# A change to a kernel

A Trainium2 kernel in raw Bass for eight cores. Each change is traced through the code before it is run; then its result is given, and at the end why.

## The inputs

From the reference program:

~~~python
kernel_name = 'mk_seq_preln_d1_jaxref_1024_773b11'
def setup_inputs(seed: int = 0):
    np.random.seed(seed)
    _w = jnp.asarray
    def _L0_attn_setup():
        import jax, jax.numpy as jnp
        import numpy as np
        key = jax.random.key(seed)
        ks = jax.random.split(key, 5)
        B, T, D = (4, 4096, 1024)
        x = jax.random.normal(ks[0], (B, T, D), dtype=jnp.float32)
        Wqkv = jax.random.normal(ks[1], (D, 3 * D), dtype=jnp.float32) * D ** (-0.5)
        bqkv = jax.random.normal(ks[2], (3 * D,), dtype=jnp.float32) * 0.02
        Wout = jax.random.normal(ks[3], (D, D), dtype=jnp.float32) * D ** (-0.5)
        bout = jax.random.normal(ks[4], (D,), dtype=jnp.float32) * 0.02
        return {'x': x, 'Wqkv': Wqkv, 'bqkv': bqkv, 'Wout': Wout, 'bout': bout}
    _L0_attn_in = _L0_attn_setup()
    def _L0_ffn_setup():
        import jax, jax.numpy as jnp
        import numpy as np
        LN_EPS = 1e-05
        def layer_norm(x, g, b):
            mu = jnp.mean(x, axis=-1, keepdims=True)
            var = jnp.mean(jnp.square(x - mu), axis=-1, keepdims=True)
            return (x - mu) * jax.lax.rsqrt(var + LN_EPS) * g + b
        def ternary_quant(w):
            scale = 1.0 / jnp.clip(jnp.mean(jnp.abs(w)), 1e-05)
            wq = jnp.clip(jnp.round(w * scale), -1.0, 1.0) / scale
            return w + jax.lax.stop_gradient(wq - w)
        key = jax.random.key(seed)
        ks = jax.random.split(key, 3)
        dim, hidden = (1024, 4096)
        B, S = (8, 1024)
        x = jax.random.normal(ks[0], (B, S, dim), dtype=jnp.float32)
        w1 = jax.random.normal(ks[1], (hidden, dim), dtype=jnp.float32) * 0.02
        w2 = jax.random.normal(ks[2], (dim, hidden), dtype=jnp.float32) * 0.02
        return {'x': x, 'ln1_g': jnp.ones((dim,), jnp.float32), 'ln1_b': jnp.zeros((dim,), jnp.float32), 'w1': w1, 'b1': jnp.zeros((hidden,), jnp.float32), 'ln2_g': jnp.ones((hidden,), jnp.float32), 'ln2_b': jnp.zeros((hidden,), jnp.float32), 'w2': w2, 'b2': jnp.zeros((dim,), jnp.float32)}
    _L0_ffn_in = _L0_ffn_setup()
    _d = {
        "L0_attn_x": _L0_attn_in["x"],
        "L0_attn_Wqkv": _L0_attn_in["Wqkv"],
        "L0_attn_bqkv": _L0_attn_in["bqkv"],
        "L0_attn_Wout": _L0_attn_in["Wout"],
        "L0_attn_bout": _L0_attn_in["bout"],
        "L0_ffn_ln1_g": _L0_ffn_in["ln1_g"],
        "L0_ffn_ln1_b": _L0_ffn_in["ln1_b"],
        "L0_ffn_w1": _L0_ffn_in["w1"],
        "L0_ffn_b1": _L0_ffn_in["b1"],
        "L0_ffn_ln2_g": _L0_ffn_in["ln2_g"],
        "L0_ffn_ln2_b": _L0_ffn_in["ln2_b"],
        "L0_ffn_w2": _L0_ffn_in["w2"],
        "L0_ffn_b2": _L0_ffn_in["b2"],
    }
    _x0 = _d["L0_attn_x"]
    _d["L0_attn_x"] = jax.random.normal(jax.random.fold_in(jax.random.key(seed), 1), (8, 4096, 1024), dtype=_x0.dtype)
    del _x0
    return _d
~~~

## The kernel

This version passes the check below. Parts that the changes do not touch are left out, as marked.

~~~python
import numpy as np
import ml_dtypes
from contextlib import ExitStack
from itertools import islice
import concourse.bass as bass
import concourse.mybir as mybir
from concourse.bass_utils import run_bass_kernel_spmd
F32 = mybir.dt.float32
BF16 = mybir.dt.bfloat16
FP8 = mybir.dt.float8e4
I8 = mybir.dt.int8
AF = mybir.ActivationFunctionType
ALU = mybir.AluOpType
AX = mybir.AxisListType
D = 1024
H = 4096
E3 = 3 * D
EPS = 1e-5
C_BQ = 0
C_G1 = 8
C_B1L = 16
C_B1F = 24
C_G2 = 56
C_B2L = 88
N_COLS = 120
NQ1 = 20
NK = 3
class Sem:
    def __init__(self, nc, es, name):
        self.h = es.enter_context(nc.semaphore(name))
        self.name = name
        self.n = 0
    def inc(self, inst, k=1):
        inst.then_inc(self.h, k)
        self.n += k
        return inst
def build_program(T):
    NT = T // 128
    NG = NT // 4
    nc = bass.Bass("TRN2", target_bir_lowering=False)
    x_d = nc.dram_tensor("x", [T, D], F32, kind="ExternalInput").ap()
    wqkv_d = nc.dram_tensor("wqkv", [D, E3], F32, kind="ExternalInput").ap()
    wout_d = nc.dram_tensor("wout", [D, D], F32, kind="ExternalInput").ap()
    w1t_d = nc.dram_tensor("w1t", [D, H], F32, kind="ExternalInput").ap()
    w2t_d = nc.dram_tensor("w2t", [H, D], F32, kind="ExternalInput").ap()
    cols_d = nc.dram_tensor("cols", [128, N_COLS], F32, kind="ExternalInput").ap()
    bkv_d = nc.dram_tensor("bkv", [1, 2 * D], F32, kind="ExternalInput").ap()
    bout_d = nc.dram_tensor("bout", [1, D], F32, kind="ExternalInput").ap()
    b2_d = nc.dram_tensor("b2", [1, D], F32, kind="ExternalInput").ap()
    out_d = nc.dram_tensor("out", [T, D], F32, kind="ExternalOutput").ap()
    x2_d = nc.dram_tensor("x2scr", [T, D], F32, kind="Internal").ap()
    zs_d = nc.dram_tensor("zscr", [4 * 128, 8 * 512], BF16, kind="Internal").ap()
# ... lines 53 to 58 left out
    def sb(name, shape, dtype):
        return es.enter_context(nc.sbuf_tensor(name, shape, dtype))
    with nc.sbuf_tensor("z1T", [128, 8 * T], BF16) as z1T:
        pass
    with nc.sbuf_tensor("hold_z", [128, 4 * T], F32) as hold_z:
# ... lines 64 to 72 left out
    onesf = sb("onesf", [128, 128], F32)
    cols = sb("cols_sb", [128, N_COLS], F32)
    gb4 = sb("gb4", [128, 128], BF16)
    cst = sb("cst", [128, 4], F32)
# ... lines 77 to 84 left out
    def sbA(name, shape, dtype):
        return esA.enter_context(nc.sbuf_tensor(name, shape, dtype))
# ... lines 87 to 90 left out
    with nc.sbuf_tensor("kb4", [128, 4 * D], F32) as kb4:
        pass
    wq = sbA("wq", [128, 8 * D], BF16)
    with nc.sbuf_tensor("hold_o", [128, 3 * D], F32) as hold_o:
# ... lines 95 to 98 left out
    with nc.sbuf_tensor("brow", [1, 2 * D], F32) as brow:
        pass
    wst = sbA("wst", [128, 4 * 1024], F32)
# ... lines 102 to 107 left out
    def sbB(name, shape, dtype):
        return esB.enter_context(nc.sbuf_tensor(name, shape, dtype))
# ... lines 110 to 123 left out
    def sbC(name, shape, dtype):
        return esC.enter_context(nc.sbuf_tensor(name, shape, dtype))
# ... lines 126 to 141 left out
    tps = p1.enter_context(nc.psum_tensor("tps", [128, D], BF16))
    mis = p1.enter_context(nc.psum_tensor("mis", [128, 512], F32))
    kvps = [p1.enter_context(nc.psum_tensor(f"kvps{i}", [128, D], F32)) for i in range(3)]
    p1.close()
    p2 = ExitStack()
    q0ps = p2.enter_context(nc.psum_tensor("q0ps", [128, 512], F32))
    p2.enter_context(nc.psum_tensor("pad_mis2", [128, 512], F32))
    q1ps = p2.enter_context(nc.psum_tensor("q1ps", [128, 512], F32))
    zps = p2.enter_context(nc.psum_tensor("zps", [128, 1024], BF16))
    patt = [p2.enter_context(nc.psum_tensor(f"patt{i}", [128, D], F32)) for i in range(2)]
# ... lines 152 to 154 left out
    y1p0 = p3.enter_context(nc.psum_tensor("y1p0", [128, 512], F32))
    p3.enter_context(nc.psum_tensor("pad_mis3", [128, 512], F32))
    y1p1 = p3.enter_context(nc.psum_tensor("y1p1", [128, 512], F32))
    y2x = p3.enter_context(nc.psum_tensor("y2x", [128, 512], F32))
    y2p = [p3.enter_context(nc.psum_tensor(f"y2p{i}", [128, D], F32)) for i in range(2)]
    p3.close()
    y1p = [y1p0, y1p1]
    def S(name):
        return Sem(nc, es, name)
    xl = [S(f"xl{i}") for i in range(4)]
    wl = [S(f"wl{i}") for i in range(4)]
# ... lines 166 to 169 left out
    kwl = [S(f"kwl{i}") for i in range(8)]
    vwl = [S(f"vwl{i}") for i in range(8)]
    wql = S("wql"); wol = [S(f"wol{i}") for i in range(2)]
    idl = S("idl"); coll = S("coll"); bkl = S("bkl"); bkm = S("bkm"); bkd = S("bkd"); boutl = S("boutl")
    b2l = S("b2l"); sell = S("sell")
    cini = S("cini"); gbd = S("gbd")
    bnd = S("bnd"); lsd = S("lsd"); h1d = S("h1d"); tpd = S("tpd"); hev = S("hev")
    kvm = S("kvm"); kve = S("kve"); knd = S("knd"); pd = S("pd"); acd = S("acd")
    wca = S("wca"); mrd = S("mrd"); mmm = S("mmm"); msc = S("msc"); q1d = S("q1d")
    kvf = S("kvf"); q0e = S("q0e"); wsd = S("wsd")
    qmm = S("qmm"); qrd = S("qrd"); nad = S("nad"); qnm = S("qnm"); qns = S("qns")
# ... lines 181 to 190 left out
             + [hold_z[:, (12 + q) * D:(13 + q) * D] for q in range(4)])
    NHELD = len(holds)
    held_at = {NQ1 - NHELD + q: holds[q] for q in range(NHELD)}
    held = list(held_at)
    rounds = held[7:9] + held[:4] + held[9:] + held[4:7]
    wseq = ([("m1", i) for i in range(32) if i not in held_at] + [("m1", i) for i in held]
            + [("m2", i) for i in range(12)])
    m2s = iter(range(12, 32))
    q1s = iter(range(NQ1 - NHELD))
    for k in range(NHELD):
        wseq += [("h1", rounds[k])] + [("m2", i) for i in islice(m2s, 2)]
        if k % 2 == 1:
            wseq.append(("q1", next(q1s)))
    wseq += [("m2", i) for i in m2s] + [("q1", i) for i in q1s]
    NW = len(wseq)
    wstep = [min(NK + i // 3, NT - 1) for i in range(NW)]
    of_step = [[i for i in range(NW) if wstep[i] == j] for j in range(NT)]
    wload = [i for i in range(NW) if wseq[i][0] != "h1"]
    load_of = {i: n for n, i in enumerate(wload)}
    ring_of = {}
    for i in wload:
        if not (wseq[i][0] == "m1" and wseq[i][1] in held_at):
            ring_of[i] = len(ring_of) % 4
    round_seq = [i for i, w in enumerate(wseq) if w[0] in ("q1", "h1")]
    round_no = {i: n for n, i in enumerate(round_seq)}
    round_pos = {w[1]: i for i, w in enumerate(wseq) if w[0] in ("q1", "h1")}
    m1_last = max(i for i, w in enumerate(wseq) if w[0] == "m1")
    m2_last = max(i for i, w in enumerate(wseq) if w[0] == "m2")
    STEP_M1 = wstep[m1_last] + 1
    STEP_M2 = wstep[m2_last] + 1
    assert sorted(round_pos) == list(range(NQ1)) and sum(w[0] == "m2" for w in wseq) == 32
    assert wstep[round_seq[0]] >= STEP_M1 + 3 and STEP_M2 + 1 < NT
    def held_done(*buffers):
        return max(round_pos[held[b]] for b in buffers) + 1
    N1H = 2 * (32 - NQ1)
    NH = N1H + 2 * 32
    halves = [list(range(3 * t, min(3 * t + 3, NH))) for t in range(NT)]
    assert 3 * (NT - 2) >= NH
    def w1_src(i):
        c, qd = i // 4, i % 4
        return w1t_d[c * 128:(c + 1) * 128, qd * 1024:(qd + 1) * 1024]
    def w2_src(r):
        return w2t_d[r * 128:(r + 1) * 128, :]
    def w1_dst(i):
        c, qd = i // 4, i % 4
        return w1q[:, c * H + qd * 1024:c * H + (qd + 1) * 1024]
    def wslot(s):
        return wst[:, s * 1024:(s + 1) * 1024]
    def w2slot(h):
        return wst2[:, (h % 3) * 512:(h % 3 + 1) * 512]
    def half_src(h):
        if h < N1H:
            i, hh = NQ1 + h // 2, h % 2
            return w1_src(i)[:, hh * 512:(hh + 1) * 512]
        r, hh = (h - N1H) // 2, h % 2
        return w2_src(r)[:, hh * 512:(hh + 1) * 512]
    def half_dst(h):
        if h < N1H:
            i, hh = NQ1 + h // 2, h % 2
            return w1_dst(i)[:, hh * 512:(hh + 1) * 512]
        k = h - N1H
        return w2blk(k // 2, k % 2)
    def xslot(n):
        return xr[:, (n % 4) * D:(n % 4 + 1) * D]
    def x2slot(t):
        return x2r[:, (t % 4) * D:(t % 4 + 1) * D]
    def rows(dram, t):
        return dram[t * 128:(t + 1) * 128, :]
    def qblock(s, e, i):
        r, k = (e // 2, i) if s % 2 == 0 else (i, e // 2)
        o = r * 1024 + (e % 2) * 512 + k * 128
        return qT[:, o:o + 128]
    def qchunk(s, e):
        q4 = qT[:, :].rearrange("p (r k) -> p r k", r=4)
        if s % 2 == 0:
            return q4[:, e // 2, (e % 2) * 512:(e % 2 + 1) * 512]
        o = (e % 2) * 512 + (e // 2) * 128
        return q4[:, :, o:o + 128]
    def qpsum(s, e):
        if s == 0 and 2 <= e < 6:
            return patt[(e - 2) // 2][:, (e % 2) * 512:(e % 2 + 1) * 512]
        return qps[e % 2][:, :]
# ... lines 273 to 275 left out
    def kbuf(j):
        return kb4[:, j * D:(j + 1) * D] if j < NK else kb[:, :]
    def vbuf(j):
        return kb4[:, 3 * D:4 * D] if j == 1 else vb[:, :]
    def zslot(g):
        return g if g < 4 else 2 + g % 2
    def zgroup(slot):
        return z1T[:, slot * 4096:(slot + 1) * 4096]
    def ztile(n):
        zg = zgroup(n // 4).rearrange("p (c t) -> p c t", c=8)
        return zg[:, :, (n % 4) * 128:(n % 4 + 1) * 128]
    def zblock(n, c):
        o = (n // 4) * 4096 + c * 512 + (n % 4) * 128
        return z1T[:, o:o + 128]
    def zmoving(slot, c):
        return z1T[:, slot * 4096 + c * 512:slot * 4096 + (c + 1) * 512]
    def w2blk(r, hh):
        o = hh * 16384 + r * 512
        return w2q[:, o:o + 512]
    def hq(j, i):
        return h4T[:, :].rearrange("p (r t) -> p r t", r=32)[
            :, 16 * j:16 * j + 16, 256 * i:256 * i + 256]
    def s3d(st):
        return st[:, :].rearrange("p (r t) -> p r t", r=16)
    def left(p, r, u):
        o = u * 128
        if p in (1, 2):
            o += ((p - 1) * 16 + r) * 512
            return h4T[:, o:o + 128]
        if p in (4, 7):
            o += 256 + ((16 if p == 4 else 0) + r) * 512
            return h4T[:, o:o + 128]
        st = {3: s4t, 5: s1t, 6: s2t}[p]
        return st[:, r * 256 + o:r * 256 + o + 128]
    def right(p, r):
        if p == 1:
            return w2blk(r, 0)
        if p == 2:
            return w2blk(16 + r, 0)
        if p == 3:
            return w2blk(16 + r, 1)
        tw = {4: t4w, 5: t1w, 6: t2w, 7: t3w}[p]
        return tw[:, r * 512:(r + 1) * 512]
    def pbank(p, u):
        if p in (1, 6, 7):
            return y2p[0][:, u * 512:(u + 1) * 512]
        if p in (2, 5, 3):
            return y2p[1][:, u * 512:(u + 1) * 512]
        return y1p1[:, :] if u else y2x[:, :]
    pseq = [(p, u) for p in (1, 2, 4, 6, 5, 7, 3) for u in range(2)]
    reads = {(1, 0): [(0, 0)], (1, 1): [(1, 0)], (2, 0): [(0, 0)], (2, 1): [(1, 0)],
# ... lines 327 to 329 left out
    def y2_done(g):
        return 0 if g < 0 else 4 + 14 * g
    def rd_of(g, p, u):
        return 14 * (g - 1) + pseq.index((p, u)) + 1
    def out_order(g):
        return [4 * g + i for i in ((0, 1, 2, 3) if g == 0 else (2, 3, 0, 1))]
    stores = [t for g in range(NG) for t in out_order(g)]
    with es, nc.Block() as block:
        @block.sync
        def _(sy):
            def load_x(n):
                xl[n % 4].inc(sy.dma_start(out=xslot(n), in_=rows(x_d, n % NT)), 16)
            def store_z(g):
                sy.wait_ge(zev.h, 4 * g + 4)
                zst[g - 4].inc(sy.dma_start(out=zs_d[(g - 4) * 128:(g - 3) * 128, :],
                                            in_=zgroup(g)), 16)
            load_x(0)
            load_x(1)
            load_x(2)
            sy.wait_ge(kwl[6].h, 16)
            load_x(3)
            for j in range(NT):
                sy.wait_ge(h1d.h, j + 1)
                if j < 4:
                    sy.wait_ge((vwl[1], vwl[3], vwl[5], vwl[7])[j].h, 16)
                load_x(j + 4)
            for t in range(NT - 4):
                sy.wait_ge(x2s[t % 4].h, 16 * (t // 4 + 1))
                sy.wait_ge(z1d.h, t + 1)
                load_x(NT + t + 4)
                if t % 4 == 1 and 4 <= t // 4 - 1 < 7:
                    store_z(t // 4 - 1)
            for k in range(4):
                sy.wait_ge(x2s[k].h, 16 * (NT // 4))
            sy.wait_ge(z1d.h, NT)
            for t in range(4):
                x2l[t].inc(sy.dma_start(out=x2slot(t), in_=rows(x2_d, t)), 16)
            sy.wait_ge(zpm.h, NT)
            sell.inc(sy.dma_start(out=selb[:, :], in_=sel_d.ap()), 16)
            b2l.inc(sy.dma_start(out=beta2b[:, :], in_=b2_d.broadcast_to([128, D])), 16)
            store_z(6)
            store_z(7)
            for k, t in enumerate(stores):
                sy.wait_ge(od.h, k + 1)
                ost[t % 4].inc(sy.dma_start(out=rows(out_d, t), in_=x2slot(t)), 16)
                if t + 4 < NT:
                    sy.wait_ge(ost[t % 4].h, 16 * (t // 4 + 1))
                    x2l[t % 4].inc(sy.dma_start(out=x2slot(t), in_=rows(x2_d, t + 4)), 16)
                g = k // 4
                if k % 4 == 3 and 1 <= g < 5:
                    sy.wait_ge(y1d.h, 32 * (g + 2))
                    sy.wait_ge(zst[g - 1].h, 16)
                    zld[g - 1].inc(sy.dma_start(out=zgroup(zslot(g + 3)),
                                                in_=zs_d[(g - 1) * 128:g * 128, :]), 16)
            for k in range(4):
                sy.wait_ge(ost[k].h, 16 * (NT // 4))
        @block.gpsimd
        def _(gp):
            for c in range(8):
                kwl[c].inc(gp.dma_start(out=wkv[:, c * 2 * D:c * 2 * D + D],
                                        in_=wqkv_d[c * 128:(c + 1) * 128, D:2 * D]), 16)
            for c in range(8):
                vwl[c].inc(gp.dma_start(out=wkv[:, c * 2 * D + D:(c + 1) * 2 * D],
                                        in_=wqkv_d[c * 128:(c + 1) * 128, 2 * D:3 * D]), 16)
            acd.inc(gp.memset(acc[:, :], 0.0))
            def accumulate(u):
                gp.wait_ge(pd.h, u + 1)
                gp.wait_ge(acd.h, u + 1)
                acd.inc(gp.tensor_tensor(out=acc[:, :], in0=acc[:, :], in1=vbuf(u),
                                         op=ALU.add))
            for j in range(NT):
                if j >= 1:
                    accumulate(j - 1)
                if j == 24:
                    gp.wait_ge(wca.h, held_done(0, 1, 2, 3))
                    for c in range(8):
                        wql.inc(gp.dma_start(out=wq[:, c * D:(c + 1) * D],
                                             in_=wqkv_d[c * 128:(c + 1) * 128, 0:D]), 16)
                if j == 30:
                    gp.wait_ge(wca.h, held_done(4, 5, 6))
                    for c in range(6):
                        wol[0].inc(gp.dma_start(out=wout[:, c * D:(c + 1) * D],
                                                in_=wout_d[c * 128:(c + 1) * 128, :]), 16)
            accumulate(NT - 1)
            gp.wait_ge(acd.h, NT + 1)
            for c in range(6, 8):
                wol[1].inc(gp.dma_start(out=wout[:, c * D:(c + 1) * D],
                                        in_=wout_d[c * 128:(c + 1) * 128, :]), 16)
            def xb(t):
                n = NT + t
                if t == 0:
                    gp.wait_ge(boutl.h, 16)
                gp.wait_ge(xl[n % 4].h, 16 * (n // 4 + 1))
                xbd.inc(gp.tensor_tensor(out=xslot(n), in0=xslot(n), in1=boutb[:, :],
                                         op=ALU.add))
            def norm_add(s, e):
                gp.wait_ge(qrd.h, 8 * s + e + 1)
                b = sq[:, (e % 2) * 512:(e % 2 + 1) * 512]
                if e == 0:
                    if s >= 1:
                        gp.wait_ge(qnm.h, s)
                    nad.inc(gp.tensor_copy(out=nacc[:, :], in_=b))
                else:
                    gp.wait_ge(nad.h, 8 * s + e)
                    nad.inc(gp.tensor_tensor(out=nacc[:, :], in0=nacc[:, :], in1=b,
                                             op=ALU.add))
            for e in range(4):
# ... lines 437 to 447 left out
            for g in range(NG):
                for m in range(32):
                    k = 32 * g + m
                    gp.wait_ge(sqd.h, k + 1)
                    a = accq[:, (g % 2) * 512:(g % 2 + 1) * 512]
                    b = sqb[:, (m % 2) * 512:(m % 2 + 1) * 512]
                    if m == 0:
                        if g >= 2:
                            gp.wait_ge(smm.h, g - 1)
                        aqd.inc(gp.tensor_copy(out=a, in_=b))
                    else:
                        gp.wait_ge(aqd.h, k)
                        aqd.inc(gp.tensor_tensor(out=a, in0=a, in1=b, op=ALU.add))
                if g == 0:
                    gp.wait_ge(cbd.h, 2)
                for t in range(4) if g == 0 else ():
                    gp.wait_ge(x2l[t % 4].h, 16 * (t // 4 + 1))
                    xb2.inc(gp.tensor_tensor(out=x2slot(t), in0=x2slot(t),
                                             in1=beta2b[:, :], op=ALU.add))
        @block.scalar
        def _(sc):
            idl.inc(sc.dma_start(out=identb[:, :], in_=ident_d.ap()), 16)
            bkl.inc(sc.dma_start(out=brow[:, :], in_=bkv_d), 16)
            coll.inc(sc.dma_start(out=cols[:, :], in_=cols_d), 16)
            def ln_std(n, tile_scale, tile_bias):
                st = stA[:, (n % 4) * 16:(n % 4 + 1) * 16]
                sc.wait_ge(bnd.h, n + 1)
                lsd.inc(sc.activation(out=st[:, 14:15], in_=st[:, 13:14], func=AF.Sqrt,
                                      scale=tile_scale, bias=tile_bias))
            def wplace(i):
                return wslot(ring_of[i]) if i in ring_of else held_at[wseq[i][1]]
            def load_w(n):
                i = wload[n]
                kind, ch = wseq[i]
                src = w2_src(ch) if kind == "m2" else w1_src(ch)
                if kind == "m1" and ch == held[0]:
                    sc.wait_ge(pd.h, NK)
                    sc.wait_ge(acd.h, 3)
                wl[n % 4].inc(sc.dma_start(out=wplace(i), in_=src), 16)
            def consume(i):
                kind, ch = wseq[i]
                if kind != "h1":
                    n = load_of[i]
                    sc.wait_ge(wl[n % 4].h, 16 * (n // 4 + 1))
                if kind in ("q1", "h1"):
                    r = round_no[i]
                    if r == 0:
                        sc.wait_ge(msc.h, 1)
                    if r >= 2:
                        sc.wait_ge(q1d.h, r - 1)
                    wca.inc(sc.activation(out=r8[:, (r % 2) * 1024:(r % 2 + 1) * 1024],
                                          in_=held_at[ch] if kind == "h1" else wplace(i),
                                          func=AF.Identity,
                                          scale=mc[:, 1:2], bias=cst[:, 2:3]))
                else:
                    col = ch if kind == "m1" else 32 + ch
                    junk = wplace(i)
                    if i not in ring_of:
                        junk = jk[:, :]
                        sc.drain()
                    wca.inc(sc.activation(out=junk, in_=wplace(i), func=AF.Abs,
                                          accum_out=wpart[:, col:col + 1]))
                    if i not in ring_of:
                        sc.drain()
                if kind != "h1" and n >= 1 and n + 3 < len(wload):
                    sc.wait_ge(wca.h, wload[n - 1] + 1)
                    load_w(n + 3)
            def h1_norm(n):
                st = stA[:, (n % 4) * 16:(n % 4 + 1) * 16]
                sc.wait_ge(rsd.h, n + 1)
                if n >= 2:
                    sc.wait_ge(tpd.h, n - 1)
                h1d.inc(sc.activation(out=h1[:, (n % 2) * D:(n % 2 + 1) * D], in_=xslot(n),
                                      func=AF.Identity, scale=st[:, 15:16],
                                      bias=st[:, 13:14]))
            def k_norm(j):
                ks = kst[:, (j % 4) * 3:(j % 4 + 1) * 3]
                sc.wait_ge(kve.h, kv_pos[j, 0] + 1)
                sc.activation(out=jk[:, :], in_=kbuf(j), func=AF.Square,
                              accum_out=ks[:, 0:1])
                sc.drain()
                knd.inc(sc.activation(out=ks[:, 1:2], in_=ks[:, 0:1], func=AF.Sqrt))
            def bias_evac(v):
                sc.wait_ge(bkm.h, 1)
                bkd.inc(sc.activation(out=bkvb[:, v * D:(v + 1) * D], in_=kvps[v + 1][:, :],
                                      func=AF.Identity, bias=cst[:, 2:3]))
            sc.wait_ge(cini.h, 1)
            for n in range(3):
                ln_std(n, 1.0, cst[:, 0:1])
                h1_norm(n)
                if n < 2:
                    bias_evac(n)
            for u in range(NK):
                k_norm(u)
            for n in range(3, 5):
                ln_std(n, 1.0, cst[:, 0:1])
                h1_norm(n)
            sc.wait_ge(vwl[6].h, 16)
            for n in range(4):
                load_w(n)
            ln_std(5, 1.0, cst[:, 0:1])
            h1_norm(5)
            for j in range(NK, NT):
                if j + 3 < NT:
                    ln_std(j + 3, 1.0, cst[:, 0:1])
                k_norm(j)
                if j + 3 < NT:
                    h1_norm(j + 3)
                for i in of_step[j]:
                    consume(i)
            def load_w2(h):
                w2l[h % 3].inc(sc.dma_start(out=w2slot(h), in_=half_src(h)), 16)
            def round2(h):
                sc.wait_ge(w2l[h % 3].h, 16 * (h // 3 + 1))
                if h == N1H:
                    sc.wait_ge(msc.h, 2)
                if h >= 2:
                    sc.wait_ge(q2d.h, h - 1)
                k = 1 if h < N1H else 3
                r2d.inc(sc.activation(out=r82[:, (h % 2) * 512:(h % 2 + 1) * 512],
                                      in_=w2slot(h), func=AF.Identity,
                                      scale=mc[:, k:k + 1], bias=cst[:, 2:3]))
                if h >= 1 and h + 2 < NH:
                    sc.wait_ge(r2d.h, h)
                    load_w2(h + 2)
            def q_chunk(s, e):
# ... lines 574 to 578 left out
                if s >= 1:
                    sc.wait_ge(atm.h, 4 * (s - 1) + e // 2 + 1)
                    sc.activation(out=qchunk(s, e), in_=src, func=AF.Identity,
                                  bias=cols[:, C_BQ + e:C_BQ + e + 1])
                else:
                    sc.wait_ge(q0e.h, e + 1)
                if s >= 1 or e >= 2:
# ... lines 586 to 589 left out
            def z1_norm(t):
                st = stA[:, (t % 4) * 16:(t % 4 + 1) * 16]
                sc.wait_ge(rsd.h, NT + t + 1)
                if t == 0:
                    sc.wait_ge(knd.h, NT)
                if t >= 2:
                    sc.wait_ge(zpm.h, t - 1)
                z1d.inc(sc.activation(out=z1[:, (t % 2) * D:(t % 2 + 1) * D],
                                      in_=xslot(NT + t), func=AF.Identity,
                                      scale=st[:, 15:16], bias=st[:, 13:14]))
            def store_x2(t):
                x2s[t % 4].inc(sc.dma_start(out=rows(x2_d, t), in_=xslot(NT + t)), 16)
            sc.wait_ge(wca.h, NW)
            sc.wait_ge(q1d.h, NQ1)
            boutl.inc(sc.dma_start(out=boutb[:, :], in_=bout_d.broadcast_to([128, D])), 16)
# ... lines 605 to 633 left out
            def square(k):
                m = k % 32
                sc.wait_ge(gld.h, k + 1)
                if k >= 2:
                    sc.wait_ge(aqd.h, k - 1)
                sqd.inc(sc.activation(out=sqb[:, (m % 2) * 512:(m % 2 + 1) * 512],
                                      in_=h4r[:, (m % 4) * 512:(m % 4 + 1) * 512],
                                      func=AF.Square))
            def gelu(k):
                m = k % 32
                sc.wait_ge(y1d.h, k + 1)
                if k >= 4:
                    sc.wait_ge(asd.h, k - 3)
                gld.inc(sc.activation(out=h4r[:, (m % 4) * 512:(m % 4 + 1) * 512],
                                      in_=y1p[m % 2][:, :], func=AF.Gelu,
                                      scale=mc[:, 0:1],
                                      bias=cols[:, C_B1F + m:C_B1F + m + 1]))
# ... lines 651 to 655 left out
            for g in range(NG):
# ... lines 657 to 666 left out
                if g + 1 < NG:
                    sc.drain()
                    sc.activation(out=kst[:, 0:1], in_=cst[:, 2:3], func=AF.Gelu,
                                  bias=cst[:, 2:3])
        @block.tensor
        def _(te):
            def transposes(j):
                te.wait_ge(h1d.h, j + 1)
                if j >= 1:
                    te.wait_ge(hev.h, j)
                hs = h1[:, (j % 2) * D:(j % 2 + 1) * D]
                for c in range(8):
                    mm = te.transpose(out=tps[:, c * 128:(c + 1) * 128],
                                      in_=hs[:, c * 128:(c + 1) * 128],
                                      identity=identb[:, :])
                tpd.inc(mm)
            def kv_part(j, v, c):
                ps = kvps[kv_pos[j, v] % 3]
                for hh in range(2):
                    w0 = c * 2 * D + v * D + hh * 512
                    mm = te.matmul(out=ps[:, hh * 512:(hh + 1) * 512],
                                   lhsT=zblock(j, c),
                                   rhs=wkv[:, w0:w0 + 512],
                                   start=(c == 0), stop=(c == 7))
                return mm
            def kv_mm(j, v):
                if v == 0:
                    te.wait_ge(hev.h, j + 1)
                te.wait_ge(kve.h, kv_pos[j, v] - 2)
                for c in range(8):
                    mm = kv_part(j, v, c)
                kvm.inc(mm)
            def scale_sums(w):
                te.wait_ge(mrd.h, w + 1)
                mmm.inc(te.matmul(out=mis[:, w:w + 1], lhsT=onesf[:, :], rhs=mc[:, 8 + w:9 + w],
                                  start=True, stop=True))
            te.wait_ge(bkl.h, 16)
            te.wait_ge(cini.h, 1)
            for k in range(4):
                mm = te.matmul(out=kvps[1 + k // 2][:, (k % 2) * 512:(k % 2 + 1) * 512],
                               lhsT=onesf[0:1, :], rhs=brow[0:1, k * 512:(k + 1) * 512],
                               start=True, stop=True)
            bkm.inc(mm)
            te.wait_ge(idl.h, 16)
            for u in range(NK):
                transposes(u)
                te.wait_ge(hev.h, u + 1)
                if u >= 1:
                    te.wait_ge(bkd.h, u)
                for c in range(2):
                    te.wait_ge(kwl[c].h, 16)
                    kv_part(u, 0, c)
            for c in range(2, 8):
                te.wait_ge(kwl[c].h, 16)
                for u in range(NK):
                    mm = kv_part(u, 0, c)
                    if c == 7:
                        kvm.inc(mm)
            for c in range(8):
                te.wait_ge(vwl[c].h, 16)
                for u in range(NK):
                    if c == 0:
                        te.wait_ge(kve.h, u + 1)
                    mm = kv_part(u, 1, c)
                    if c == 7:
                        kvm.inc(mm)
                if c in (3, 6):
                    transposes(NK + c // 6)
            for j in range(NK, NT):
                kv_mm(j, 0)
                if j + 2 < NT:
                    transposes(j + 2)
                if j == STEP_M1 + 1:
                    scale_sums(0)
                if j == STEP_M2 + 1:
                    scale_sums(1)
                kv_mm(j, 1)
            def q_mm(s, e):
                k = 8 * s + e
                if k == 0:
                    te.wait_ge(wql.h, 16 * 8)
                if k == 1:
                    te.wait_ge(kve.h, 2 * NT)
# ... lines 750 to 772 left out
            def z_transposes(t):
                te.wait_ge(z1d.h, t + 1)
                if t >= 1:
                    te.wait_ge(zev.h, t)
                zs = z1[:, (t % 2) * D:(t % 2 + 1) * D]
                for c in range(8):
                    mm = te.transpose(out=zps[:, c * 128:(c + 1) * 128],
                                      in_=zs[:, c * 128:(c + 1) * 128],
                                      identity=identb[:, :])
                zpm.inc(mm)
            def query_norms(s):
                te.wait_ge(nad.h, 8 * s + 8)
                for k in range(4):
                    mm = te.matmul(out=mis[:, 16 + k:17 + k],
                                   lhsT=nacc[:, k * 128:(k + 1) * 128],
                                   rhs=onesf[:, 0:1], start=True, stop=True)
                qnm.inc(mm)
# ... lines 790 to 853 left out
            def product(g, p, u):
                if p == 1:
                    if g == 1:
                        te.wait_ge(od.h, 4)
                    else:
                        te.wait_ge(y2r.h, rd_of(g - 1, 7, u))
                    te.wait_ge(h4d.h, 32 * g + 16)
                elif p == 2:
                    if g >= 2:
                        te.wait_ge(y2r.h, rd_of(g - 1, 3, u))
                    te.wait_ge(h4d.h, 32 * g + 32)
                elif p == 4 and u == 0:
                    te.wait_ge(asd.h, 32 * g + 32)
                elif p in (6, 7, 5, 3):
                    before = {6: 1, 7: 6, 5: 2, 3: 5}[p]
                    te.wait_ge(ssd.h, 4 * (g - 1) + {5: 1, 6: 2, 7: 3, 3: 4}[p])
                    te.wait_ge(y2r.h, rd_of(g, before, u))
                if g == 1 and p in (4, 6, 5, 7):
                    te.wait_ge(td.h, {5: 1, 7: 2, 6: 3, 4: 4}[p])
                for r in range(16):
                    mm = te.matmul(out=pbank(p, u), lhsT=left(p, r, u), rhs=right(p, r),
                                   start=(r == 0 and p in (1, 2, 4, 5)),
                                   stop=(r == 15), skip_group_check=True)
                y2d.inc(mm)
            def statistics(g):
                te.wait_ge(aqd.h, 32 * g + 32)
                te.wait_ge(asd.h, 32 * g + 32)
                for i in range(4):
                    te.matmul(out=mis[:, 24 + i:25 + i],
                              lhsT=accs[:, (g % 2) * 512 + i * 128:(g % 2) * 512 + (i + 1) * 128],
                              rhs=onesf[:, 0:1], start=True, stop=True)
                    mm = te.matmul(out=mis[:, 28 + i:29 + i],
                                   lhsT=accq[:, (g % 2) * 512 + i * 128:(g % 2) * 512 + (i + 1) * 128],
                                   rhs=onesf[:, 0:1], start=True, stop=True)
                smm.inc(mm)
# ... lines 889 to 929 left out
        def _(dv):
# ... lines 931 to 935 left out
            def stats(n):
                st = stA[:, (n % 4) * 16:(n % 4 + 1) * 16]
                xs = xslot(n)
                dv.bn_stats(out=st[:, 0:6], in_=xs[:, 0:512])
                dv.bn_stats(out=st[:, 6:12], in_=xs[:, 512:1024])
                dv.drain()
                bnd.inc(dv.bn_aggr(out=st[:, 12:14], in_=st[:, 0:12]))
            def rstd(n):
                st = stA[:, (n % 4) * 16:(n % 4 + 1) * 16]
                dv.wait_ge(lsd.h, n + 1)
                dv.reciprocal(out=st[:, 15:16], in_=st[:, 14:15])
                dv.drain()
                rsd.inc(dv.scalar_tensor_tensor(out=st[:, 13:14], in0=st[:, 12:13],
                                                scalar=-1.0, in1=st[:, 15:16],
                                                op0=ALU.mult, op1=ALU.mult))
            def stats_a1(n):
                dv.wait_ge(xl[n % 4].h, 16 * (n // 4 + 1))
                stats(n)
            def clip1(q):
                i = round_pos[q]
                r = round_no[i]
                dv.wait_ge(wca.h, i + 1)
                q1d.inc(dv.tensor_scalar(out=w1_dst(q),
                                         in0=r8[:, (r % 2) * 1024:(r % 2 + 1) * 1024],
                                         scalar1=1.0, scalar2=-1.0, op0=ALU.min,
                                         op1=ALU.max, saturate=False))
            def evac_t(n):
                dv.wait_ge(tpd.h, n + 1)
                if n == 24:
                    dv.wait_ge(wca.h, held_done(7, 8))
                if n == 28:
                    dv.wait_ge(wca.h, held_done(9, 10))
                hev.inc(dv.tensor_copy(out=ztile(n),
                                       in_=tps[:, :].rearrange("p (c t) -> p c t", c=8)))
            def evac_k(j):
                idx = kv_pos[j, 0]
                dv.wait_ge(kvm.h, idx + 1)
                if j == 0:
                    dv.wait_ge(bkd.h, 1)
                if j > NK:
                    dv.wait_ge(knd.h, j)
                    dv.wait_ge(pd.h, j)
                kve.inc(dv.tensor_tensor(out=kbuf(j), in0=kvps[idx % 3][:, :],
                                         in1=bkvb[:, 0:D], op=ALU.add))
            def evac_v(j):
                idx = kv_pos[j, 1]
                dv.wait_ge(kvm.h, idx + 1)
                if j == 0:
                    dv.wait_ge(bkd.h, 2)
                if j >= 2:
                    dv.wait_ge(acd.h, (j if j == 2 else j + 1))
                kve.inc(dv.tensor_tensor(out=vbuf(j), in0=kvps[idx % 3][:, :],
                                         in1=bkvb[:, D:2 * D], op=ALU.add))
            def product(j):
                ks = kst[:, (j % 4) * 3:(j % 4 + 1) * 3]
                dv.wait_ge(knd.h, j + 1)
                dv.reciprocal(out=ks[:, 2:3], in_=ks[:, 1:2])
                dv.drain()
                pd.inc(dv.scalar_tensor_tensor(out=vbuf(j), in0=kbuf(j),
                                               scalar=ks[:, 2:3], in1=vbuf(j),
                                               op0=ALU.mult, op1=ALU.mult))
            def means(j):
                for w, at, last in ((0, STEP_M1, m1_last), (1, STEP_M2, m2_last)):
                    if j == at:
                        dv.wait_ge(wca.h, last + 1)
                        mrd.inc(dv.reduce_sum(out=mc[:, 8 + w:9 + w],
                                              in_=wpart[:, 32 * w:32 * w + 32], axis=AX.X))
                    if j == at + 2 or (j == NT and at + 2 == NT):
                        dv.wait_ge(mmm.h, w + 1)
                        dv.tensor_scalar(out=mc[:, 2 * w:2 * w + 1], in0=mis[:, w:w + 1],
                                         scalar1=1.0 / (H * D), scalar2=EPS,
                                         op0=ALU.mult, op1=ALU.max)
                        dv.drain()
                        msc.inc(dv.reciprocal(out=mc[:, 2 * w + 1:2 * w + 2],
                                              in_=mc[:, 2 * w:2 * w + 1]))
                        dv.drain()
            for n in range(3):
                stats_a1(n)
                rstd(n)
                evac_t(n)
            for u in range(NK):
                evac_k(u)
            for n in range(3, 5):
                stats_a1(n)
                rstd(n)
                evac_t(n)
            evac_v(0)
            product(0)
            evac_v(1)
            product(1)
            stats_a1(5)
            evac_v(2)
            product(2)
            rstd(5)
            for j in range(NK, NT):
                if j > NK:
                    evac_v(j - 1)
                    product(j - 1)
                if j + 3 < NT:
                    stats_a1(j + 3)
                evac_k(j)
                if j + 3 < NT:
                    rstd(j + 3)
                if j + 2 < NT:
                    evac_t(j + 2)
                for i in of_step[j - 1]:
                    if i in round_no:
                        clip1(wseq[i][1])
                means(j)
                if j == 4:
# ... lines 1046 to 1055 left out
            product(NT - 1)
            for i in of_step[NT - 1]:
                if i in round_no:
                    clip1(wseq[i][1])
            means(NT)
            def clip2(h):
                dv.wait_ge(r2d.h, h + 1)
                if h == N1H:
                    dv.wait_ge(kvm.h, 2 * NT)
                q2d.inc(dv.tensor_scalar(out=half_dst(h),
                                         in0=r82[:, (h % 2) * 512:(h % 2 + 1) * 512],
                                         scalar1=1.0, scalar2=-1.0, op0=ALU.min,
                                         op1=ALU.max, saturate=False))
            def z_evac(t):
                dv.wait_ge(zpm.h, t + 1)
                for c in range(8):
                    last = dv.tensor_scalar(
                        out=zblock(t, c),
                        in0=zps[:, c * 128:(c + 1) * 128],
                        scalar1=cols[:, C_G1 + c:C_G1 + c + 1],
                        scalar2=cols[:, C_B1L + c:C_B1L + c + 1],
                        op0=ALU.mult, op1=ALU.add)
                zev.inc(last)
            def residual(s, i):
                t = 4 * s + i
                dv.wait_ge(atm.h, t + 1)
                dv.wait_ge(xbd.h, t + 1)
                x2d.inc(dv.scalar_tensor_tensor(
                    out=xslot(NT + t), in0=patt[t % 2][:, :],
                    scalar=qst[:, (s % 2) * 8 + 4 + i:(s % 2) * 8 + 5 + i],
                    in1=xslot(NT + t), op0=ALU.mult, op1=ALU.add))
                dv.drain()
            def weight_sum(p, q):
                f = slice(q * 2048, (q + 1) * 2048)
                b12, b21, b22 = (w2q[:, a:a + 8192] for a in (16384, 8192, 24576))
                out, in0, in1 = {5: (t1w, b12, w2q[:, 0:8192]), 7: (t3w, b22, b12),
                                 6: (t2w, b22, t1w), 4: (t4w, b21, t2w)}[p]
                last = dv.tensor_tensor(out=out[:, f], in0=in0[:, f], in1=in1[:, f],
                                        saturate=False, op=ALU.subtract)
                if q == 3:
                    td.inc(last)
                    dv.drain()
            def q0_evac(e):
                dv.wait_ge(qmm.h, e + 1)
                q0e.inc(dv.tensor_scalar(out=qchunk(0, e), in0=qpsum(0, e),
                                         scalar1=cols[:, C_BQ + e:C_BQ + e + 1],
                                         scalar2=None, op0=ALU.add))
            def scale_wout(c):
                if c == 0:
                    dv.wait_ge(wol[0].h, 16 * 6)
                if c == 6:
                    dv.wait_ge(wol[1].h, 16 * 2)
                w = wout[:, c * D:(c + 1) * D]
                wsd.inc(dv.tensor_scalar(out=w, in0=w, scalar1=kvc[:, c:c + 1],
                                         scalar2=None, op0=ALU.mult))
# ... lines 1111 to 1179 left out
            def tail(g, i):
                t = 4 * g + i
                sv = sB[:, (g % 2) * 32:(g % 2 + 1) * 32]
                xs = x2slot(t)
                dv.wait_ge(xb2.h, t + 1)
                dv.scalar_tensor_tensor(out=xs, in0=cs2b[:, :], scalar=sv[:, 28 + i:29 + i],
                                        in1=xs, op0=ALU.mult, op1=ALU.add)
                dv.wait_ge(y2d.h, t + 1)
                dv.drain()
                od.inc(dv.scalar_tensor_tensor(out=xs, in0=y2p[t % 2][:, :],
                                               scalar=sv[:, 24 + i:25 + i], in1=xs,
                                               op0=ALU.mult, op1=ALU.add))
# ... lines 1192 to 1204 left out
            def factors(g):
                sv = sB[:, (g % 2) * 32:(g % 2 + 1) * 32]
                dv.wait_ge(sd2.h, g + 1)
                dv.reciprocal(out=sv[:, 20:24], in_=sv[:, 16:20])
                dv.drain()
                dv.tensor_scalar(out=sv[:, 24:28], in0=sv[:, 20:24], scalar1=mc[:, 2:3],
                                 scalar2=None, op0=ALU.mult)
                dv.scalar_tensor_tensor(out=sv[:, 28:32], in0=sv[:, 0:4], scalar=-1.0,
                                        in1=sv[:, 20:24], op0=ALU.mult, op1=ALU.mult)
                dv.drain()
            def constants(g, i):
                t = 4 * g + i
                xs = x2slot(t)
                dv.scalar_tensor_tensor(out=xs, in0=cs2b[:, :],
                                        scalar=sB[:, (g % 2) * 32 + 28 + i:(g % 2) * 32 + 29 + i],
                                        in1=xs, op0=ALU.mult, op1=ALU.add)
                dv.drain()
                dv.tensor_tensor(out=xs, in0=xs, in1=beta2b[:, :], op=ALU.add)
                dv.drain()
# ... lines 1224 to 1301 left out
    def f32(name):
        return np.asarray(inputs[name], dtype=np.float32)
    def col(v):
        return v.reshape(-1, 128).T
# ... lines 1306 to 1326 left out
def kernel(**inputs):
    per_core = _shard_inputs(inputs)
    T = per_core[0]["x"].shape[0]
    nc = build_program(T)
    res = run_bass_kernel_spmd(nc, per_core, core_ids=list(range(len(per_core))))
    return np.stack([r["out"] for r in res.results], axis=0)
~~~

## The check

Each version is built for the chip and then run in the instruction-level simulator with its race detector on. The run must end, and the outputs must be finite and agree with the reference within bounds. A version can fail by a data race, a semaphore race, a deadlock, NaN or inf, wrong values, a read of memory that it has not written, or a refusal by the build. The simulator fills memory that was never written with NaN and refuses most reads of bytes that still belong to an earlier tile.

## Change 1, to the kernel above

~~~diff
--- before.py
+++ after.py
@@ -25,6 +25,7 @@
 N_COLS = 120
 NQ1 = 20
 NK = 3
+NFIRST = 5
 class Sem:
     def __init__(self, nc, es, name):
         self.h = es.enter_context(nc.semaphore(name))
@@ -203,7 +204,7 @@
             wseq.append(("q1", next(q1s)))
     wseq += [("m2", i) for i in m2s] + [("q1", i) for i in q1s]
     NW = len(wseq)
-    wstep = [min(NK + i // 3, NT - 1) for i in range(NW)]
+    wstep = [NK - 1 if i < NFIRST else min(NK + (i - NFIRST) // 3, NT - 1) for i in range(NW)]
     of_step = [[i for i in range(NW) if wstep[i] == j] for j in range(NT)]
     wload = [i for i in range(NW) if wseq[i][0] != "h1"]
     load_of = {i: n for n, i in enumerate(wload)}
@@ -353,6 +354,10 @@
                 if j < 4:
                     sy.wait_ge((vwl[1], vwl[3], vwl[5], vwl[7])[j].h, 16)
                 load_x(j + 4)
+                if j == 2:
+                    sy.wait_ge(vwl[6].h, 16)
+                    for n in range(4):
+                        wl[n].inc(sy.dma_start(out=wslot(n), in_=w1_src(wseq[n][1])), 16)
             for t in range(NT - 4):
                 sy.wait_ge(x2s[t % 4].h, 16 * (t // 4 + 1))
                 sy.wait_ge(z1d.h, t + 1)
@@ -400,12 +405,12 @@
             for j in range(NT):
                 if j >= 1:
                     accumulate(j - 1)
-                if j == 24:
-                    gp.wait_ge(wca.h, held_done(0, 1, 2, 3))
-                    for c in range(8):
+                if 22 <= j < 26:
+                    gp.wait_ge(wca.h, held_done(j - 22))
+                    for c in (2 * (j - 22), 2 * (j - 22) + 1):
                         wql.inc(gp.dma_start(out=wq[:, c * D:(c + 1) * D],
                                              in_=wqkv_d[c * 128:(c + 1) * 128, 0:D]), 16)
-                if j == 30:
+                if j == 29:
                     gp.wait_ge(wca.h, held_done(4, 5, 6))
                     for c in range(6):
                         wol[0].inc(gp.dma_start(out=wout[:, c * D:(c + 1) * D],
@@ -528,25 +533,22 @@
                 sc.drain()
                 knd.inc(sc.activation(out=ks[:, 1:2], in_=ks[:, 0:1], func=AF.Sqrt))
             def bias_evac(v):
-                sc.wait_ge(bkm.h, 1)
+                sc.wait_ge(bkm.h, v + 1)
                 bkd.inc(sc.activation(out=bkvb[:, v * D:(v + 1) * D], in_=kvps[v + 1][:, :],
                                       func=AF.Identity, bias=cst[:, 2:3]))
             sc.wait_ge(cini.h, 1)
             for n in range(3):
                 ln_std(n, 1.0, cst[:, 0:1])
                 h1_norm(n)
-                if n < 2:
-                    bias_evac(n)
+                if n >= 1:
+                    bias_evac(n - 1)
             for u in range(NK):
                 k_norm(u)
-            for n in range(3, 5):
+            for n in range(3, 6):
                 ln_std(n, 1.0, cst[:, 0:1])
                 h1_norm(n)
-            sc.wait_ge(vwl[6].h, 16)
-            for n in range(4):
-                load_w(n)
-            ln_std(5, 1.0, cst[:, 0:1])
-            h1_norm(5)
+            for i in of_step[NK - 1]:
+                consume(i)
             for j in range(NK, NT):
                 if j + 3 < NT:
                     ln_std(j + 3, 1.0, cst[:, 0:1])
@@ -702,14 +704,19 @@
                                   start=True, stop=True))
             te.wait_ge(bkl.h, 16)
             te.wait_ge(cini.h, 1)
-            for k in range(4):
-                mm = te.matmul(out=kvps[1 + k // 2][:, (k % 2) * 512:(k % 2 + 1) * 512],
-                               lhsT=onesf[0:1, :], rhs=brow[0:1, k * 512:(k + 1) * 512],
-                               start=True, stop=True)
-            bkm.inc(mm)
+            def bias_rows(v):
+                for k in range(2):
+                    o = v * D + k * 512
+                    mm = te.matmul(out=kvps[1 + v][:, k * 512:(k + 1) * 512],
+                                   lhsT=onesf[0:1, :], rhs=brow[0:1, o:o + 512],
+                                   start=True, stop=True)
+                bkm.inc(mm)
+            bias_rows(0)
             te.wait_ge(idl.h, 16)
             for u in range(NK):
                 transposes(u)
+                if u == 0:
+                    bias_rows(1)
                 te.wait_ge(hev.h, u + 1)
                 if u >= 1:
                     te.wait_ge(bkd.h, u)
@@ -730,8 +737,8 @@
                     mm = kv_part(u, 1, c)
                     if c == 7:
                         kvm.inc(mm)
-                if c in (3, 6):
-                    transposes(NK + c // 6)
+                if c in (4, 7):
+                    transposes(NK + c // 7)
             for j in range(NK, NT):
                 kv_mm(j, 0)
                 if j + 2 < NT:
@@ -1012,21 +1019,23 @@
             for n in range(3):
                 stats_a1(n)
                 rstd(n)
-                evac_t(n)
+                if n >= 1:
+                    evac_t(n - 1)
+            evac_t(2)
             for u in range(NK):
                 evac_k(u)
-            for n in range(3, 5):
+            for n in range(3, 6):
                 stats_a1(n)
                 rstd(n)
-                evac_t(n)
+                if n == 4:
+                    evac_t(3)
             evac_v(0)
             product(0)
+            evac_t(4)
             evac_v(1)
             product(1)
-            stats_a1(5)
             evac_v(2)
             product(2)
-            rstd(5)
             for j in range(NK, NT):
                 if j > NK:
                     evac_v(j - 1)
~~~

### Trace

1. The diff, in order.
- `NFIRST = 5`; `wstep` puts entries 0..4 in step 2 and shifts the rest.
- Sync: at `j == 2`, after `vwl[6]`, four DMAs into `wslot(0..3)` increment `wl[0..3]`.
- Pool: the `wq` loads split over j = 22..25, two chunks each; the `wout` load moves from j = 30 to 29.
- Scalar: `bias_evac(v)` waits `bkm >= v+1` and runs after `h1_norm(1)` and `h1_norm(2)`; the `load_w` prologue goes; the h1 loop runs to n = 5; `consume` runs for step 2.
- Tensor: the four bias matmuls become `bias_rows(0)`, and `bias_rows(1)` after `transposes(0)`; `transposes(3)` and `(4)` move to c = 4 and 7.
- Vector: `evac_t` calls move later; `stats_a1(5)` and `rstd(5)` move earlier.

2. Schedule arithmetic. The last m1 entry is 31, so its step is 3 + 26//3 = 11 and STEP_M1 = 12. The first round is entry 32 + 12 = 44, step 3 + 39//3 = 16, and 16 >= 15 meets the assertion. The first five entries are unheld m1 chunks, so `ring_of` is 0, 1, 2, 3, 0 and `wslot(n)` names the same place as `wplace`. `w1_src(wseq[n][1])` is the right source.

3. Can two engines incrementing `wl[n]` meet a wait wrongly? Sync gives each semaphore its first 16. The next increment of `wl[0]` is load 4, issued in `consume(1)` after `consume(0)` waited for `wl[0] >= 16`. For load 5, `consume(2)` follows `consume(1)`, which waited on `wl[1]`. Each reuse also waits `wca >= wload[n-1] + 1`. The counts stay ordered.

4. Bias PSUM. `bias_rows(0)` fills `kvps[1]` and `bias_rows(1)` fills `kvps[2]`, each in two 512-column banks. Before the first `kv_part` for u = 1 or 2, Tensor executes `te.wait_ge(bkd.h, u)`. At u = 1 that covers `bias_evac(0)`, at u = 2 `bias_evac(1)`. Each evacuation waits for its own `bkm` count, so these banks are protected.

5. Startup progress. Vector at n = 1 does `rstd(1)`, then `evac_t(0)`, which needs `tpd >= 1`; Tensor supplies that after h1d = 1. At n = 2 `rstd(2)` needs `lsd = 3`, and Scalar reaches `ln_std(2)` after `bias_evac(0)`, whose matmuls come before the transposes. `h1_norm(2)` needs rsd = 3 and tpd = 1. `evac_t(1)` and `evac_t(2)` then follow transposes 1 and 2. No cycle appears here.

6. Next trips. `h1_norm(3)` needs tpd = 2; `transposes(3)` comes after c = 4 of the value products, whose first trip needs kve = 1..3, already issued by Vector. `rstd(4)` precedes `evac_t(3)`, and `h1_norm(4)` needs only tpd = 3. `h1_norm(5)` needs tpd = 4, which its slot reuse requires. `stats_a1(5)` needs the second `xl[1]` load, issued after h1d = 2, so stA slot 1 and x slot 1 are free. `transposes(4)` needs hev = 4, given by `evac_t(3)` before `evac_v(0)`. The chain ends.

7. The new sync DMAs: who last used their bytes? `brow` is allocated as `[1, 2 * D]` F32 in a `with` that only passes, and the next line allocates `wst = sbA("wst", [128, 4 * 1024], F32)`. The released address goes to `wst`. On partition 0 brow's 8192 bytes therefore lie under wst slots 0 and 1: columns 0..1023 in slot 0, columns 1024..2047 in slot 1.

8. Who reads those bytes? `bias_rows(0)` reads columns 0..1023. `bias_rows(1)` has o = 1024 and 1536, so its two matmuls read `brow[0:1, 1024:2048]`, exactly slot 1's partition 0. The DMA for n = 1 writes slot 1.

9. Is that DMA ordered after `bias_rows(1)`? Sync's last waits before it are `h1d >= 3`, `vwl[5]` and `vwl[6]`. The vwl DMAs are issued by Pool at its start with no wait, so they carry nothing from Tensor. Only h1d = 3 remains, from `h1_norm(2)`.

10. Follow h1d = 3 back. `h1_norm(2)` waits `tpd >= 1`, attached to the last transpose of `transposes(0)`, which precedes `bias_rows(1)` on Tensor. Its wait rsd = 3 comes from `rstd(2)`; before that Vector has done only `evac_t(0)`, again tpd = 1. Earlier on Scalar stands `bias_evac(0)`, which waits bkm = 1 only. `bias_evac(1)`, the wait for bkm = 2, is issued after `h1_norm(2)`. No path from `bias_rows(1)` completing reaches h1d = 3.

11. Could queue order close it? The Trainium skill's TensorE page says matmuls start and complete in program order, so tpd = 1 proves the earlier `bias_rows(0)` complete and slot 0 is safe. It proves nothing about the two later matmuls. In the old code Scalar waited on bkm before its `load_w(1)`, when bkm covered all four matmuls; moving the load to Sync, with bkm split and `bias_evac(1)` now issued after `h1_norm(2)`, drops that order. The vwl[6] transfers probably make the overlap rare in time, but they are not an ordering.

12. Pool's split loads. `wq` takes `kb4`'s address; chunks 2k and 2k+1 (4096 bytes) are the bytes of kb4 block k. Rounds start with `held[7:9]`, then 0, 1, 2, 3, so held 0 is entry 51 (step 18) and held 3 entry 61 (step 21), before j = 22 and 25. That kb4 block k is hold k rests on omitted lines. At j = 29, accumulations 0..28 are in the Pool queue before the wait, enough for `evac_v(29)`, which needs acd = 30, and for Scalar to go through step 30. No deadlock is visible.

13. Weighing. The startup order, the PSUM reuse and the wl counts hold. The one fault met is the unordered pair: `bias_rows(1)` reading brow against Sync's DMA into wst slot 1. It exists on every schedule as a missing order, though the values would probably come out right. The forecast is that the race detector will report a data race on these SBUF bytes.

Verdict before the run: it fails with a data race (chance of passing: 14 in 100).

### Result

The version failed with a data race.

~~~text
RaceCondition: Single-core race (core 0)
WRITE(wst) without proper synchronization with prior op READ(brow) which is PE instruction #11, but this WRITE is only synchronized with PE instructions through #10. The current op is SDMA packets on HWDGE queue of SP (qSPDynamicHW) engines 0,1,2,3,4,5,6,7,8,9,10,11,12,13,14,15 (#8 on engine 0).
Prior Instruction I-4702 :  PE Matmult out=[dt.float32@kvps2_set:[[1024, 128], [1, 512]]] in=[dt.float32@brow_set+1024:[[2048, 1], [1, 512]], dt.float32@onesf_set:[[128, 1], [1, 128]]] start_tensor_calc=True stop_tensor_calc=True tile_size=(32, 128) tile_position=(0, 0) 
Current Instruction I-64 :  SP DMACopy out=[dt.float32@wst_set+1024:[[4096, 128], [1, 1024]]] in=[dt.float32@w1t_set+1024:[[4096, 128], [1, 1024]]] queue=qSPDynamicHW mode=Copy oob_is_err=True cce_op=AluOpType.bypass single_packet=False ant_dge_precooked=True  update:S[wl1]+=16
~~~

## Trying a fix

Steps 7 to 11 found this fault. PE instruction #11 is the first matmul of `bias_rows(1)`, reading `brow_set+1024` into `kvps2`; the two matmuls of `bias_rows(0)` and eight transposes make the 10 that are ordered. The unordered write is Sync's n = 1 load into `wst_set+1024`, which needs `bkm` at 2.

~~~diff
--- before.py
+++ after.py
@@ -357,4 +357,5 @@
                 if j == 2:
                     sy.wait_ge(vwl[6].h, 16)
+                    sy.wait_ge(bkm.h, 2)
                     for n in range(4):
                         wl[n].inc(sy.dma_start(out=wslot(n), in_=w1_src(wseq[n][1])), 16)
~~~

`bkm` reaches 2 only when the last bias matmul completes, so all reads of `brow`, and its load through `bkl`, precede the four writes to `wst`. Both increments come from Tensor without needing any `wl` load, so the wait closes no cycle. The `wl` counts and the rounding schedule stay as traced. What remains is a second fault hidden behind the first, perhaps in the split `wq` loads, whose hold placement rests on left-out lines. Chance of passing: 88 in 100.

The patched version passed the check.

The run confirms that with `sy.wait_ge(bkm.h, 2)` the race is gone and no second fault shows in the simulator; the patched version was not run on a chip. The patch cures the fault and keeps the rest of change 1. It gives up a possible overlap: slots 0, 2 and 3 wait as well, though only slot 1 needed it. The same wait just before the n = 1 load would also order slot 1.

## Why change 1 failed

The deciding rule is that unordered access to shared bytes is a race when at least one of the two accesses is a write. It comes from the message, and the Trainium skill's big-picture page calls such access a real hazard. In the kernel before change 1, `bias_evac` waited on a `bkm` set by the last of all four matmuls, before Scalar issued its loads. A chip could take weights as value bias; the `vwl[6]` wait may make that rare, but it is not an order against the matmuls, and the case was not run on a chip.

The trace in hindsight. The trace's forecast was right, and by the real cause. Steps 8 to 10 decided it, and they hold: they name slot 1, the reads at column 1024 and up, and `tpd` 1 as the link from Tensor. The failing run bears out the aliasing of `brow` and `wst` in step 7 and the missing order of step 10. With the `bkm` wait as its sole repair, the patched version supports steps 3, 5 and 6 in the simulator. Step 12 leaned on omitted lines for `kb4` and the holds; step 11's remark on rare overlap is a guess about timing.

To carry over. When a load moves to another queue, or an increment that covered several reads is split or moved, list every reader of the bytes that the load overwrites. Check that the load is ordered after each of them, by a wait of its own or through a chain of other waits. A count given earlier on the reader's engine does not cover the reads that come after it.
